# A change to a kernel

A Trainium2 kernel in raw Bass. Each change is traced through the code before it is run; then its result is given, and at the end why.

## The inputs

From the reference program:

~~~python
kernel_name = 'mk_sandwich_d4_jaxref_r8_0198a7'
~~~

The reference program's inputs, by name, type and shape:

~~~text
L0_attn_x: float32 [8, 256, 128]
L0_attn_w_q: float32 [128, 1024]
L0_attn_w_k: float32 [128, 1024]
L0_attn_w_v: float32 [128, 2048]
L0_attn_w_a: float32 [128, 16]
L0_attn_w_b: float32 [128, 16]
L0_attn_w_g: float32 [128, 2048]
L0_attn_w_out: float32 [2048, 128]
L0_attn_A_log: float32 [16]
L0_attn_dt_bias: float32 [16]
L0_attn_conv_q: float32 [1024, 4]
L0_attn_conv_k: float32 [1024, 4]
L0_attn_conv_v: float32 [2048, 4]
L0_attn_norm_w: float32 [128]
L0_ffn_wqkv: float32 [2, 128, 1536]
L0_ffn_q_scale: float32 [2, 64]
L0_ffn_k_scale: float32 [2, 64]
L0_ffn_wo: float32 [2, 512, 128]
L0_ffn_ln_g: float32 [2, 128]
L0_ffn_ln_b: float32 [2, 128]
L0_ffn_w1: float32 [2, 128, 682]
L0_ffn_b1: float32 [2, 682]
L0_ffn_w2: float32 [2, 341, 128]
L0_ffn_b2: float32 [2, 128]
L1_attn_W1_q: float32 [64, 256]
L1_attn_W2_q: float32 [64, 256]
L1_attn_W1_k: float32 [64, 128]
L1_attn_W2_k: float32 [64, 128]
L1_attn_Wv: float32 [128, 128]
L1_attn_bv: float32 [128]
L1_attn_Wo: float32 [128, 128]
L1_attn_bo: float32 [128]
L1_ffn_w1_w: float32 [512, 128]
L1_ffn_w1_s: float32 [512]
L1_ffn_w2_w: float32 [512, 128]
L1_ffn_w2_s: float32 [512]
L1_ffn_h1_w: float32 [512, 512]
L1_ffn_h1_s: float32 [512]
L1_ffn_h2_w: float32 [512, 512]
L1_ffn_h2_s: float32 [512]
L1_ffn_w3_w: float32 [128, 512]
L1_ffn_w3_s: float32 [128]
L2_attn_Wq: float32 [128, 1024]
L2_attn_Wk: float32 [128, 1024]
L2_attn_Wv: float32 [128, 1024]
L2_attn_Wo: float32 [1024, 128]
L2_ffn_gate_W: float32 [128, 8]
L2_ffn_gate_b: float32 [8]
L2_ffn_expert_W: float32 [8, 128, 128]
L2_ffn_expert_b: float32 [8, 128]
L3_attn_ln1_w: float32 [128]
L3_attn_ln1_b: float32 [128]
L3_attn_ln2_w: float32 [128]
L3_attn_ln2_b: float32 [128]
L3_attn_m1_W_in: float32 [512, 128]
L3_attn_m1_conv_w: float32 [256, 4]
L3_attn_m1_conv_b: float32 [256]
L3_attn_m1_W_xp: float32 [136, 256]
L3_attn_m1_W_dt: float32 [256, 8]
L3_attn_m1_dt_b: float32 [256]
L3_attn_m1_A_log: float32 [256, 64]
L3_attn_m1_D: float32 [256]
L3_attn_m1_W_out: float32 [128, 256]
L3_attn_m2_W_in: float32 [512, 128]
L3_attn_m2_conv_w: float32 [256, 4]
L3_attn_m2_conv_b: float32 [256]
L3_attn_m2_W_xp: float32 [136, 256]
L3_attn_m2_W_dt: float32 [256, 8]
L3_attn_m2_dt_b: float32 [256]
L3_attn_m2_A_log: float32 [256, 64]
L3_attn_m2_D: float32 [256]
L3_attn_m2_W_out: float32 [128, 256]
L3_ffn_w_gate: int32 [384, 128]
L3_ffn_w_up: int32 [384, 128]
L3_ffn_w_down: int32 [128, 384]
~~~

## The kernel

This version passes the check below. Parts that the changes do not touch are left out, as marked.

~~~python
from contextlib import ExitStack
import concourse.bass as bass
from concourse import mybir
F32 = mybir.dt.float32
BF16 = mybir.dt.bfloat16
I32 = mybir.dt.int32
ALU = mybir.AluOpType
ACT = mybir.ActivationFunctionType
AXX = mybir.AxisListType.X
P = 128
B, T, D = 8, 256, 128
NT = B * T // P
TPB = T // P
# ... lines 14 to 18 left out
        sb = lambda name, shape, dt=F32: ctx.enter_context(nc.sbuf_tensor(name, shape, dt))
        self.banks = ctx.enter_context(nc.psum_tensor("banks", [P, 8, 512], F32))
        self.bank = [self.banks[:, i, :] for i in range(8)]
        self.X = sb("residual", [P, NT, D])
        self.Y = sb("block_out", [P, NT, D])
        self.HT = sb("norm_featmajor", [P, B, PAD + T])
        self.H = sb("norm", [P, NT, D])
        self.ident = sb("ident", [P, P])
# ... lines 27 to 33 left out
    def sb(self, name, shape, dt=F32):
        return self.ctx.enter_context(self.nc.sbuf_tensor(f"{name}_{self.id}", shape, dt))
# ... lines 36 to 48 left out
def across(ap, n):
    return ap.unsqueeze(1).to_broadcast([ap.shape[0], n, *ap.shape[1:]])
# ... lines 51 to 72 left out
def layer_norm_steps(nc, dve, src, stats, mv, rstd, var_ready, rstd_ready, r, apply):
    HALF = NT // 2
    for half in range(2):
# ... lines 76 to 82 left out
        cols = slice(half * HALF, (half + 1) * HALF)
# ... lines 84 to 88 left out
def normalise(k, add_y=False, make_ht=True, src=None, affine=None, norm=True, meanwhile=None):
# ... lines 90 to 92 left out
    with Part(k) as p:
# ... lines 94 to 97 left out
        H = k.H
# ... lines 99 to 102 left out
        with nc.Block() as block:
# ... lines 104 to 108 left out
            def _(pool):
                nc.gpsimd.memset(half[:], -0.5)
                pool.drain()
                for n in range(2 * rounds):
                    cols = slice(n % 2 * NT // 2, (n % 2 + 1) * NT // 2)
# ... lines 114 to 179 left out
        normalise(k, add_y, meanwhile=weights)
# ... lines 181 to 249 left out
        normalise(k, add_y, meanwhile=weights)
# ... lines 251 to 289 left out
def lay_out_experts(i, d, np):
    E = 8
# ... lines 292 to 297 left out
def ffn_experts(k, add_y):
# ... lines 299 to 301 left out
    with Part(k) as p:
# ... lines 303 to 305 left out
        S, M, W, V = (p.sb(n, [P, NT, E]) for n in ("score", "mask", "weight", "tmp"))
# ... lines 307 to 309 left out
        AT = p.sb("weighted_act", [P, 2, E, D])
# ... lines 311 to 330 left out
        normalise(k, add_y, meanwhile=weights)
# ... lines 332 to 489 left out
def flash_attn(k, add_y):
# ... lines 491 to 493 left out
    HG = 4
    NP = H // HG
    with Part(k) as p:
# ... lines 497 to 502 left out
        S = p.sb("probs", [P, 2, 2, HG, T])
        SW = p.sb("weighted", [P, 2, HG, T])
        PT = p.sb("weighted_keymajor", [P, 2, HG * TPB, P])
        OT = p.sb("heads_out_featmajor", [P, 2, CB, T])
# ... lines 507 to 541 left out
        normalise(k, add_y, meanwhile=weights)
        with nc.Block() as block:
            @block.tensor
            def _(pe):
                pe.wait_ge(loaded, 96)
                def project(b, slot, n, i, o):
                    if i == 0:
                        pe.wait_ge(xb_ready, b + 1)
                    if n < 8:
                        for h in range(2):
                            c = n % 4 * 2 + h
                            mm = nc.tensor.matmul(o[:, h * T:(h + 1) * T], w["qk"[n // 4]][:, c * P:(c + 1) * P], xb[:, slot],
                                                  start=True, stop=True)
                    else:
                        t, h = (n - 8) // 2, (n - 8) % 2
                        mm = nc.tensor.matmul(o, xb[:, slot, t * P:(t + 1) * P], w["v"][:, h * 512:(h + 1) * 512],
# ... lines 558 to 563 left out
                def score(b, slot, j, u):
# ... lines 565 to 568 left out
                    for h in range(HG):
                        c, r = (j * HG + h) // 2, h % 2 * DK
                        mm = nc.tensor.matmul(k.bank[2 * u + h % 2][:, h // 2 * T:(h // 2 + 1) * T],
# ... lines 572 to 574 left out
                def turn(b, slot, j, u):
# ... lines 576 to 579 left out
                    for h in range(HG):
                        for kt in range(TPB):
                            at = h * TPB + kt
                            mm = nc.tensor.transpose(k.bank[4 + at // 4][:, at % 4 * P:(at % 4 + 1) * P],
                                                     SW[:, u, h, kt * P:(kt + 1) * P], k.ident[:])
                    mm.then_inc(turned, 1)
                def last_projection(slot, parts):
                    for n in parts:
                        t, c = n // CB, n % CB
                        mm = nc.tensor.matmul(k.bank[6][:, 256 + t * D:256 + (t + 1) * D], OT[:, slot, c, t * P:(t + 1) * P],
                                              wo[:, c, :], start=c == 0, stop=c == CB - 1)
                    return mm
                def values(b, slot, j, u):
# ... lines 593 to 596 left out
                    for h in range(HG):
                        hd = j * HG + h
                        at = h % 2 * 2 + h // 2
                        for kt in range(TPB):
                            mm = nc.tensor.matmul(k.bank[6][h % 2 * DK:(h % 2 + 1) * DK, h // 2 * P:(h // 2 + 1) * P],
                                                  v2[:, slot, kt, hd * DK:(hd + 1) * DK], PT[:, u, at * TPB + kt, :],
                                                  start=kt == 0, stop=kt == TPB - 1)
                    if u == 1 and j % 2 == 0 and not (isinstance(b, int) and b == 0):
                        mm = last_projection(1 - slot, range(4 * j, 4 * j + 8))
# ... lines 606 to 659 left out
                def out(b, slot, j, u):
                    act.wait_ge(heads, (b * NP + j) * 2 + u + 1)
                    if j == 2 and u == 1 and not (isinstance(b, int) and b == 0):
                        out_block(b - 1)
                    nc.scalar.activation(OT[:, slot, 2 * j:2 * j + 2, u * P:(u + 1) * P],
                                         k.bank[6][:, 0:2 * P].rearrange("p (c t) -> p c t", t=P), ACT.Copy).then_inc(heads_out, 1)
# ... lines 666 to 773 left out
def plucker_attn(k, add_y):
# ... lines 775 to 779 left out
    with Part(k) as p:
# ... lines 781 to 785 left out
        HALF, STEP = H // 2, P + DH
# ... lines 787 to 794 left out
        E = p.sb("probs", [P, 2, 4, T + P])
        rsum = p.sb("rsum", [P // 2, 2, T])
        OT = p.sb("heads_out_featmajor", [P, T])
# ... lines 798 to 801 left out
        ot_ready, final, done = (p.sem(n) for n in ("ot_ready", "final", "done"))
# ... lines 803 to 810 left out
        normalise(k, add_y, meanwhile=weights)
        with nc.Block() as block:
            @block.tensor
            def _(pe):
                pe.wait_ge(loaded, 80)
                def out_of(pe, b, g):
# ... lines 817 to 822 left out
                    for r in range(4):
                        h = 4 * g + r
                        first, last = h % HALF == 0, h % HALF == HALF - 1
# ... lines 826 to 909 left out
            def _(dve):
# ... lines 911 to 946 left out
                def spread(b):
                    if not (isinstance(b, int) and b == 0):
                        dve.wait_ge(heads, b * G)
                    for t in range(TPB):
                        for a in range(2):
                            cols = slice(a * P // 2, (a + 1) * P // 2)
# ... lines 953 to 1068 left out
def window_attention_layer(k, l, add_y):
    nc, H, DK, HALF = k.nc, 8, 64, 32
    CB, HG, NU, W0, W1 = H * DK // P, 4, 2, P, 192
    with Part(k) as p:
# ... lines 1073 to 1082 left out
        S = p.sb("scores", [P, 2, HG, W0 + W1])
        E = p.sb("probs", [P, 2, HG, W0 + T])
# ... lines 1085 to 1088 left out
        OT = p.sb("heads_out_featmajor", [P, CB, T])
# ... lines 1090 to 1119 left out
        with nc.Block() as block:
            @block.tensor
            def _(pe):
# ... lines 1123 to 1181 left out
                def turn_out(b, u):
                    pe.wait_ge(q["heads_out"], b * NU + u + 1)
                    for n in range(2 * TPB):
                        c, t = 2 * u + n // TPB, n % TPB
                        i = nc.tensor.transpose(k.bank[7][:, n * P:(n + 1) * P], O[:, t, c * P:(c + 1) * P], k.ident[:])
                    i.then_inc(q["o_turned"], 1)
# ... lines 1188 to 1218 left out
            def _(act):
                def move_v(b):
                    act.wait_ge(q["read_out"], b * TPB + TPB)
                    after(act, "heads", b * NU)
                    nc.scalar.activation(v[:], raw[:, :, 2, :], ACT.Copy).then_inc(q["v_moved"], 1)
                def read_out(b, t):
# ... lines 1225 to 1228 left out
                    nc.scalar.activation(raw[:, t], k.banks[:, 4:7, :], ACT.Copy).then_inc(q["read_out"], 1)
                def copy_turned(b, n):
                    act.wait_ge(q["turned"], b * 4 + n + 1)
                    nc.scalar.activation(qkT[:, n // 2, :, 0:P], k.bank[n].rearrange("p (c t) -> p c t", c=CB),
                                         ACT.Copy).then_inc(q["t_act"], 1)
# ... lines 1234 to 1242 left out
                def copy_probs(b, u):
                    for n in (0, 1):
                        act.wait_ge(q["p_turned"], (b * NU + u) * 3 + n + 1)
                        nc.scalar.activation(ET[:, u, 4 * n:4 * n + 4, :], k.bank[TB + n].rearrange("p (a t) -> p a t", t=P),
                                             ACT.Copy).then_inc(q["pt_act"], 1)
                def copy_out(b, u):
                    act.wait_ge(q["o_turned"], b * NU + u + 1)
                    nc.scalar.activation(OT[:, 2 * u:2 * u + 2, :], k.bank[7].rearrange("p (c t) -> p c t", t=T),
                                         ACT.Copy).then_inc(q["ot_ready"], 1)
# ... lines 1252 to 1271 left out
            def _(pool):
# ... lines 1273 to 1280 left out
                def front(b):
# ... lines 1282 to 1288 left out
                    for t in range(TPB):
                        pool.wait_ge(q["normed"], b * TPB + t + 1)
                        for a in range(2):
                            g.tensor_tensor(qk[:, t, a], qn[:, t, a], across(tab[:, t, a, 0, :], H), ALU.mult).then_inc(q["turned_part"], 1)
# ... lines 1293 to 1296 left out
            def _(dve):
# ... lines 1298 to 1351 left out
                def out(b, u):
                    dve.wait_ge(q["heads"], b * NU + u + 1)
                    vv.reciprocal(rs[:, u], rs[:, u])
                    dve.drain()
                    for t in range(TPB):
                        i = vv.tensor_tensor(O[:, t, u * 256:(u + 1) * 256].rearrange("p (h d) -> p h d", d=DK),
                                             hout[:, t], over(rs[:, u, :, t], DK), ALU.mult)
                    i.then_inc(q["heads_out"], 1)
                def add_y(b):
                    dve.wait_ge(q["final"], b + 1)
                    y = k.Y[:, bass.ds(b * TPB, TPB), :]
                    vv.tensor_tensor(y, k.bank[7][:, 0:TPB * D].rearrange("p (t d) -> p t d", d=D), y, ALU.add).then_inc(q["y_added"], 1)
                    dve.drain()
# ... lines 1365 to 1393 left out
def window_ffn_layer(k, l):
    nc, KB, CH = k.nc, 3, 512
    NCH, bpc = B * T // CH, CH // T
    with Part(k) as p:
# ... lines 1398 to 1409 left out
        with nc.Block() as block:
# ... lines 1411 to 1435 left out
            def _(dve):
                dve.sem_inc(out, 1)
# ... lines 1438 to 1440 left out
                with dve.Fori(0, NCH) as c:
                    for ob in range(KB):
                        dve.wait_ge(gated, c * KB + ob + 1)
                        nc.vector.scalar_tensor_tensor(out=hid[:, ob, :], in0=k.bank[ob], scalar=b1[:, 0, ob:ob + 1],
                                                       in1=gate[:, ob, :], op0=ALU.add, op1=ALU.mult).then_inc(prod, 1)
                    dve.wait_ge(down, c + 1)
                    y = k.Y[:, bass.ds(c * (CH // P), CH // P), :]
                    nc.vector.tensor_tensor(y, k.bank[6].rearrange("p (t d) -> p t d", d=D), y, ALU.add).then_inc(out, 1)
# ... lines 1449 to 1466 left out
def gated_delta(k, add_y):
    normalise(k, add_y)
    nc, H, DK, DV, HG = k.nc, 16, 64, 128, 4
    NG = H // HG
    NQ = B * NG
    KD, VD = H * DK, H * DV
    TH = NT * H
    LAG, DEPTH, RING, BK, BLOCKS = 2, 4, 4, 16, 8
    with Part(k) as p:
        wq, wk, wv = p.sb("wq", [P, KD]), p.sb("wk", [P, KD]), p.sb("wv", [P, VD])
        wg, wout = p.sb("wg", [P, VD]), p.sb("wout", [P, H, D])
        tri, hide, ident = p.sb("tri", [P, 2, P]), p.sb("hide", [P, P], BF16), p.sb("ident_bf16", [P, P], BF16)
# ... lines 1479 to 1481 left out
        delta_prologue(k, p, dict(wq=wq, wk=wk, wv=wv, wg=wg, wout=wout, tri=tri, hide=hide, ident=ident, merge=merge,
                                  halves=halves, taps=taps, expo=expo, g=g, nbeta=nbeta, lam=lam, nlam=nlam, dlast=dlast))
        qk, v = p.sb("qk", [P, RING, 4, T]), p.sb("v", [P, RING, TPB, HG, DV])
        AT, PT = p.sb("A_turned", [P, RING, TPB, HG, P]), p.sb("QK_turned", [P, RING, TPB, HG, P])
# ... lines 1486 to 1489 left out
        sse, rn = p.sb("norms", [P, RING, TPB, 2 * HG]), p.sb("norm_powers", [P, RING, TPB, 2 * HG])
        snb, sp, rq2 = (p.sb(n, [P, RING, TPB, HG]) for n in ("minus_beta_k", "beta_k", "q_power"))
        Tm, TT = p.sb("inv", [P, 2, TPB, HG, P]), p.sb("inv_turned", [P, 2, TPB, HG, P])
        step4, step5, step6 = (p.sb(f"steps{l}", [P, TPB, HG, P]) for l in (4, 5, 6))
        N, U = p.sb("blocks", [64, BK, BK]), p.sb("blocks_inv", [64, BK, BK])
# ... lines 1495 to 1505 stand in the diff
        def wait(eng, name, n):
            if isinstance(n, int) and n <= 0:
                return
            eng.wait_ge(q[name], n)
        def quads(eng, step, start):
            at = lambda b, hg: (b * NG + hg, b, hg)
            start()
            for s in range(NG):
                step(*[at(0, s - n) if s >= n else None for n in range(DEPTH)])
            with eng.Fori(1, B) as b:
                for s in range(NG):
# ... lines 1517 to 1526 stand in the diff
            @block.sync
            def _(sp_):
                def step(a, x1, x2, x3):
                    if a is not None:
                        qa, b, hg = a
                        wait(sp_, "AP", 2 * qa + 2)
                        for r in range(BLOCKS):
                            rows = slice(r * BK, (r + 1) * BK)
                            sp_.dma_start(blocks[0, r].rearrange("l j i -> j l i"),
                                          AT[rows, hg, :, :, rows].rearrange("j c h i -> j (c h) i")).then_inc(q["passed"], 16)
                        wait(sp_, "passed", 16 * BLOCKS * (qa + 1))
                        wait(sp_, "inverted", qa)
                        sp_.dma_start(N[:], blocks[0].rearrange("r l j i -> (r l) j i")).then_inc(q["there"], 16)
                        wait(sp_, "inverted", qa + 1)
                        wait(sp_, "zeroed", qa + 1)
                        sp_.dma_start(blocks[1].rearrange("r l j i -> (r l) j i"), U[:]).then_inc(q["passing"], 16)
                        wait(sp_, "passing", 16 * (qa + 1))
                        for r in range(BLOCKS):
                            rows = slice(r * BK, (r + 1) * BK)
                            sp_.dma_start(TT[rows, hg % 2, :, :, rows].rearrange("j c h i -> j (c h) i"),
                                          blocks[1, r].rearrange("l j i -> j l i")).then_inc(q["back"], 16)
                quads(sp_, step, lambda: None)
            @block.tensor
            def _(pe):
                mm, tr = nc.tensor.matmul, nc.tensor.transpose
                hd = lambda bank, h: k.bank[bank][:, h * P:(h + 1) * P]
                part = lambda h: slice(h % 2 * 64, h % 2 * 64 + 64)
                def project(a, n):
                    qa, b, hg = a
                    if n < 2:
                        wait(pe, "vtok", 2 * qa - 1 + n)
# ... lines 1558 to 1569 stand in the diff
                    x = k.HT[:, bass.ds(b, 1), PAD:].rearrange("p a t -> p (a t)")
                    for m in range(2):
                        i = mm(k.bank[4 + n % 2][:, m * T:(m + 1) * T], w[:, (first + m) * P:(first + m + 1) * P], x,
                               start=True, stop=True)
                    i.then_inc(q["proj"], 1)
                def decays(a, c):
# ... lines 1576 to 1578 left out
                    mm(k.bank[6 + c], tri[:, 1, :], flat(rD[:, c]), start=True, stop=False)
                    mm(k.bank[6 + c], ident[:], across(hide[:], HG), start=False, stop=True).then_inc(q["Dps"], 1)
                def sum_squares(a):
# ... lines 1582 to 1584 left out
                    for c in range(TPB):
                        for n in range(4):
                            i = mm(k.bank[6][:, c * 8 + n * 2:c * 8 + n * 2 + 2], sq[:, n, c * P:(c + 1) * P], halves[:],
# ... lines 1588 to 1594 left out
                def products(a, c):
# ... lines 1596 to 1601 left out
                    pe.sem_inc(q["through_pe"], 1)
                    cols = slice(c * P, (c + 1) * P)
# ... lines 1604 to 1608 left out
                def turn_v(a, c):
                    qa = a[0]
                    wait(pe, "gate", 2 * (qa - LAG) + c + 1)
                    if c == 0:
                        wait(pe, "silu_v", qa + 1)
                        wait(pe, "conv", 4 * qa + 3)
                    else:
                        wait(pe, "conv", 4 * qa + 4)
                    for h in range(HG):
                        i = tr(hd(4 + c, h), vT[:, h, c * P:(c + 1) * P], k.ident[:])
                    i.then_inc(q["vturn"], 1)
                def merge_y(e, l, c):
# ... lines 1621 to 1625 left out
                        wait(pe, "z", 2 * qe)
                    elif l == 1:
                        wait(pe, "T32", qe + 1)
                    else:
# ... lines 1630 to 1638 stand in the diff
                    s = (16, 32, 64)[l]
                    wait(pe, "Ystep", 6 * qe + 2 * l + c + 1)
# ... lines 1641 to 1657 stand in the diff
                def solve(e, c):
                    qe, b, hg = e
                    wait(pe, "TTc", 4 * qe + 2 + c + 1)
                    if c == 0:
                        wait(pe, "vtok", 2 * qe + 1)
                    else:
                        wait(pe, "w1", qe + 1)
                    for h in range(HG):
                        i = mm(hd(c, h), TT[:, hg % 2, c, h, :], v[:, hg, c, h, :], start=True, stop=True)
                    i.then_inc(q["dps"], 1)
                def outputs(e, c):
# ... lines 1669 to 1672 left out
                    for h in range(HG):
                        i = mm(hd(2, h), PT[:, hg, c, h, :], v[:, hg, c, h, :], start=True, stop=True)
                    i.then_inc(q["Ops"], 1)
                def state(e):
                    qe, b, hg = e
                    wait(pe, "wd", qe + 1)
                    for n in range(2):
                        i = mm(k.bank[1][:, n * 256:(n + 1) * 256], ktok[:, hg, n, :],
                               wd[:, 2 * n:2 * n + 2, :].rearrange("p h d -> p (h d)"), start=True, stop=True)
                    i.then_inc(q["Sps"], 1)
                def from_state(e):
                    qe, b, hg = e
                    wait(pe, "S", qe + 1)
                    wait(pe, "TTc", 4 * qe + 4)
                    pe.sem_inc(q["through_pe"], 1)
                    for w in range(2):
                        for h in range(HG):
                            n = h // 2
                            i = mm(k.bank[h % 2 * 3][:, w * 256 + n * P:w * 256 + (n + 1) * P], qk[part(h), hg, 2 - 2 * w + n, P:],
                                   S[part(h), n, :], start=True, stop=True)
                    i.then_inc(q["KSQS"], 1)
                def turn_y(a, e, c):
                    qe = e[0]
                    wait(pe, "y", 2 * qe + c + 1)
                    if c == 0:
                        wait(pe, "gate", 2 * qe + 1)
                        if a is not None:
                            wait(pe, "vtok", 2 * a[0] + 1)
                    elif a is not None:
                        wait(pe, "conv", 4 * a[0] + 1)
# ... lines 1703 to 1722 stand in the diff
                    if x3:
                        turn_y(x1, x3, 0)
                    if x1:
                        turn_v(x1, 1)
                    if x2:
                        merge_y(x2, 0, 0)
                        merge_y(x2, 0, 1)
                        merge_t(x2, 0, 0)
                        merge_t(x2, 0, 1)
# ... lines 1732 to 1739 stand in the diff
                    if x0:
                        project(x0, 1)
                    if x3:
                        turn_y(x0, x3, 1)
                    if x2:
                        merge_t(x2, 1, 0)
                        merge_t(x2, 1, 1)
# ... lines 1747 to 1753 stand in the diff
                        merge_t(x2, 2, 0)
                    if x0:
                        sum_squares(x0)
                    if x2:
# ... lines 1758 to 1773 left out
                        solve(x2, 1)
                        project_gate(x0, x2, 1)
                    if x0:
                        turn_v(x0, 0)
# ... lines 1778 to 1783 stand in the diff
                def tap3(a, n):
                    qa, b, hg = a
                    wait(act, "proj", 4 * qa + n + 1)
# ... lines 1787 to 1791 left out
                    act.sem_inc(q["through_act"], 1)
                    first = (hg * 2, 8 + hg * 2, 16 + hg * 4, 18 + hg * 4)[n]
                    for m in range(2):
                        dst = (qk[:, hg, m], qk[:, hg, 2 + m], vT[:, m], vT[:, 2 + m])[n]
                        i = fn(dst, k.bank[4 + n % 2][:, m * T:(m + 1) * T], ACT.Identity, scale=taps[:, first + m, 3:4])
                    i.then_inc(q["tap3"], 1)
                def exp_decay(a, c):
                    qa = a[0]
                    wait(act, "Dps", 2 * qa + c + 1)
                    fn(flat(Dm[:, c]), k.bank[6 + c], ACT.Exp).then_inc(q["Dexp"], 1)
                def silu_qk(a):
                    qa, b, hg = a
                    wait(act, "conv", 4 * qa + 2)
                    wait(act, "ssps", qa)
                    x = qk[:, hg].rearrange("p n t -> p (n t)")
                    fn(x, x, ACT.Silu).then_inc(q["silu_qk"], 1)
                def square_qk(a):
# ... lines 1809 to 1812 left out
                    fn(sq[:].rearrange("p n t -> p (n t)"), x, ACT.Square).then_inc(q["sq"], 1)
                def silu_v(a):
                    wait(act, "conv", 4 * a[0] + 4)
                    x = vT[:].rearrange("p n t -> p (n t)")
                    fn(x, x, ACT.Silu).then_inc(q["silu_v"], 1)
                def copy_k(a):
                    qa, b, hg = a
                    wait(act, "kturn", qa + 1)
                    fn(ktok[:, hg].rearrange("p n t -> p (n t)"), k.bank[7][:, 0:2 * P], ACT.Copy).then_inc(q["ktok"], 1)
                def copy_v(a, c):
                    qa, b, hg = a
                    wait(act, "vturn", 2 * qa + c + 1)
                    wait(act, "rn", qa + 1)
                    act.sem_inc(q["through_act"], 1)
                    for h in range(HG):
                        i = fn(v[:, hg, c, h, :], k.bank[4 + c][:, h * P:(h + 1) * P], ACT.Identity,
                               scale=rn[:, hg, c, HG + h:HG + h + 1])
                    i.then_inc(q["vtok"], 1)
# ... lines 1831 to 1838 stand in the diff
                    wait(act, "y", 2 * (qe - 1) + c + 1)
                    fn(flat(gate[:, c]), k.bank[4 + c], ACT.Silu).then_inc(q["gate"], 1)
                def scale_z(e, c):
# ... lines 1842 to 1844 left out
                    act.sem_inc(q["through_act"], 1)
                    for h in range(HG):
                        i = fn(v[:, hg, c, h, :], k.bank[c][:, h * P:(h + 1) * P], ACT.Identity, scale=sp[:, hg, c, h:h + 1])
                    i.then_inc(q["z"], 1)
                def copy_o(e):
                    qe, b, hg = e
                    wait(act, "Ops", 2 * qe + 1)
                    wait(act, "wd", qe + 1)
                    act.sem_inc(q["through_act"], 1)
                    fn(flat(v[:, hg, 0]), k.bank[2], ACT.Copy)
                    wait(act, "osum", 2 * qe)
                    fn(flat(sqo[:]), k.bank[2], ACT.Square).then_inc(q["O0"], 1)
                def square_o(e):
# ... lines 1858 to 1860 left out
                    fn(flat(sqo[:]), flat(v[:, hg, 1]), ACT.Square).then_inc(q["Osq"], 1)
# ... lines 1862 to 1868 left out
                def copy_y(e, c):
                    qe = e[0]
                    wait(act, "yTps", 2 * qe + c + 1)
                    fn(flat(yT[:, c]), k.bank[4], ACT.Copy).then_inc(q["yT"], 1)
# ... lines 1873 to 1913 left out
            def _(pool):
                tt = nc.gpsimd.tensor_tensor
                def alone():
                    pool.sem_inc(q["through_pool"], 1)
                def col(x, e, c):
                    return x[:, bass.ds(e[1] * (TPB * H) + e[2] * HG + c * H, HG)]
                def mask_g(a):
                    qa = a[0]
                    for c in range(TPB):
                        wait(pool, "Dps", 2 * (qa - 1) + c + 1)
                        alone()
                        tt(rD[:, c], across(tri[:, 0, :], HG), over(col(g, a, c), P), ALU.mult).then_inc(q["rD"], 1)
                def zero(a):
# ... lines 1927 to 1929 left out
                    nc.gpsimd.memset(TT[:, hg % 2], 0.0).then_inc(q["zeroed"], 1)
                def invert(a):
                    qa = a[0]
                    wait(pool, "there", 16 * (qa + 1))
                    wait(pool, "back", 16 * BLOCKS * qa)
# ... lines 1935 to 1946 left out
                    i.then_inc(q["inverted"], 1)
                def norm_powers(a):
# ... lines 1949 to 1951 left out
                    tt(rn[:, hg].rearrange("p c h -> p (c h)"), sse[:, hg].rearrange("p c h -> p (c h)"), expo[:],
                       ALU.pow).then_inc(q["rn"], 1)
                def weigh(e):
# ... lines 1955 to 1958 left out
                    tt(wd[:], v[:, hg, 0], over(col(dlast, e, 0), DV), ALU.mult).then_inc(q["wd"], 1)
                def gate_y(e, c):
# ... lines 1961 to 1970 left out
                    tt(v[:, hg, c], v[:, hg, c], gate[:, c], ALU.mult).then_inc(q["y"], 1)
                def step(x0, x1, x2, x3):
                    if x0:
                        mask_g(x0)
                    if x3:
                        weigh(x3)
                    if x1:
                        norm_powers(x1)
                    if x3:
                        gate_y(x3, 0)
                    if x1:
                        zero(x1)
                    if x3:
                        gate_y(x3, 1)
                    if x1:
                        invert(x1)
                quads(pool, step, lambda: pool.wait_ge(q["ready"], 2))
            @block.vector
            def _(dve):
# ... lines 1990 to 2001 stand in the diff
                    return x[:, bass.ds(e[1] * (TPB * H) + (e[2] * HG + c * H + h), 1)]
                def load_x(a):
                    qa, b, hg = a
                    wait(dve, "gps", 2 * (qa - LAG))
                    dve.sem_inc(q["through_dve"], 1)
                    vv.tensor_copy(xb[:], k.HT[:, bass.ds(b, 1), PAD:].rearrange("p a t -> p (a t)")).then_inc(q["xb"], 1)
                def conv(a, n):
                    qa, b, hg = a
                    wait(dve, "tap3", 4 * qa + n + 1)
                    first = (hg * 2, 8 + hg * 2, 16 + hg * 4, 18 + hg * 4)[n]
                    for j in (2, 1, 0):
                        back = 3 - j
                        for m in range(2):
                            dst = (qk[:, hg, m], qk[:, hg, 2 + m], vT[:, m], vT[:, 2 + m])[n]
                            i = stt(out=dst[:, back:], in0=k.bank[4 + n % 2][:, m * T:(m + 1) * T - back],
                                    scalar=taps[:, first + m, j:j + 1], in1=dst[:, back:], op0=ALU.mult, op1=ALU.add)
                        if j:
                            dve.drain()
                    i.then_inc(q["conv"], 1)
# ... lines 2021 to 2027 left out
                def turn_16(e):
                    qe, b, hg = e
                    wait(dve, "back", 16 * BLOCKS * (qe + 1))
                    wait(dve, "Yps", 6 * (qe - 1))
                    dve.sem_inc(q["through_dve"], 1)
# ... lines 2033 to 2039 left out
                def add_4(e, c):
# ... lines 2041 to 2043 left out
                    tt(t, packed(2 + c, 16), t, ALU.add).then_inc(q["TT4"], 1)
                def step_5(e, c):
# ... lines 2046 to 2048 left out
                    vv.tensor_copy(step5[96:128, c, :, 64:96], y[96:128, :, 1, :]).then_inc(q["Ystep"], 1)
                def turn_64(e):
                    qe, b, hg = e
                    wait(dve, "TTc", 4 * qe + 2)
                    vv.transpose(Tm[32:64, hg % 2, :, :, 0:32].rearrange("p c h t -> p (c h) t"),
                                 TT[0:32, hg % 2, :, :, 32:64].rearrange("p c h t -> p (c h) t")).then_inc(q["T64"], 1)
                def step_6(e, c):
                    wait(dve, "Yps", 6 * e[0] + 4 + c + 1)
                    vv.tensor_copy(step6[64:128, c, :, 0:64], packed(c, 64)[64:128, :, 0, :]).then_inc(q["Ystep"], 1)
# ... lines 2058 to 2072 left out
                def mask_products(a, c):
# ... lines 2074 to 2077 left out
                    dve.sem_inc(q["through_dve"], 1)
# ... lines 2079 to 2086 left out
                def subtract_memory(e):
                    qe, b, hg = e
                    wait(dve, "KSQS", qe + 1)
                    wait(dve, "vtok", 2 * qe + 2)
                    dve.sem_inc(q["through_dve"], 1)
                    for h in range(HG):
                        ks = k.bank[h % 2 * 3][:, h // 2 * P:(h // 2 + 1) * P]
                        i = stt(out=v[:, hg, 1, h, :], in0=ks, scalar=col(nlam, e, 1, h), in1=v[:, hg, 1, h, :],
                                op0=ALU.mult, op1=ALU.add)
                    i.then_inc(q["w1"], 1)
                def add_o(e):
                    qe, b, hg = e
                    wait(dve, "Ops", 2 * qe + 2)
                    dve.sem_inc(q["through_dve"], 1)
# ... lines 2101 to 2104 left out
                    tt(v[:, hg, 1], k.bank[2].rearrange("p (h t) -> p h t", h=HG), v[:, hg, 1], ALU.add).then_inc(q["O1"], 1)
                def sum_o(e, c):
                    qe, b, hg = e
                    wait(dve, "O0" if c == 0 else "Osq", qe + 1)
                    vv.tensor_reduce(os_[:, c], sqo[:], AXX, ALU.add)
                    dve.drain()
# ... lines 2111 to 2122 stand in the diff
                    if x2:
                        step_4(x2, 0)
                    if x3:
                        sum_o(x3, 1)
                    if x2:
                        step_4(x2, 1)
                        add_4(x2, 0)
# ... lines 2130 to 2137 stand in the diff
                        step_5(x2, 0)
                        step_5(x2, 1)
                    if x0:
                        conv(x0, 1)
                    if x2:
                        turn_64(x2)
                        step_6(x2, 0)
                    if x0:
# ... lines 2146 to 2152 stand in the diff
                        conv(x0, 3)
                        mask_products(x0, 0)
                    if x2:
                        subtract_memory(x2)
                        sum_o(x2, 0)
                    if x0:
                        mask_products(x0, 1)
                    if x1:
                        turn_16(x1)
# ... lines 2162 to 2167 stand in the diff
    with Part(k) as own:
        z, e, u, l, r = (own.sb(n, [P, NT, H]) for n in ("z", "e", "u", "l", "r"))
        hide, nw = own.sb("hide_f32", [P, P]), own.sb("norm_w", [P, 1])
        names = ("small", "rest", "ab", "z", "exped", "u", "logged", "alog", "g", "cum", "lam")
# ... lines 2172 to 2174 left out
        with nc.Block() as block:
            @block.sync
            def _(sp):
# ... lines 2178 to 2182 left out
                for n in ("wq", "wk", "wv", "wg", "wout", "merge", "halves", "taps", "expo"):
# ... lines 2184 to 2212 left out
            def _(dve):
# ... lines 2214 to 2216 left out
                v.tensor_tensor(z[:], ab[:, :, 0:H], across(al[:, 1, :], NT), ALU.add).then_inc(q["z"], 1)
# ... lines 2218 to 2238 left out
                v.tensor_copy(m["ident"][:], k.ident[:])
# ... lines 2240 to 2242 left out
def lay_out_mamba(i, d, np):
    E, N, R = 2 * D, 64, D // 16
# ... lines 2245 to 2269 left out
        normalise(k, add_y, meanwhile=weights)
# ... lines 2271 to 2279 left out
def add_norm_to_input(k, p, affine):
# ... lines 2281 to 2284 left out
    with nc.Block() as block:
        @block.gpsimd
        def _(pool):
            nc.gpsimd.memset(half[:], -0.5)
            pool.drain()
            for n in range(2):
                cols = slice(n * NT // 2, (n + 1) * NT // 2)
                pool.wait_ge(var_ready, n + 1)
                nc.gpsimd.tensor_tensor(rstd[:, cols], rstd[:, cols], half[:, cols], ALU.pow).then_inc(rstd_ready, 1)
# ... lines 2294 to 2306 left out
SCH = 512
# ... lines 2308 to 2322 left out
    m["wout"] = p.sb("w_out", [P, SE, D])
    return m
def mamba_inputs(k, m, mem):
# ... lines 2326 to 2328 left out
    with Part(k) as p:
# ... lines 2330 to 2339 left out
        with nc.Block() as block:
# ... lines 2341 to 2374 left out
            def _(act):
                act.wait_ge(q["loaded"], 112)
                for blk in (0, 1):
                    if blk == 1:
                        act.wait_ge(q["conved"], 1)
                    for c in range(SNC):
                        act.wait_ge(q["proj"], blk * 4 + c + 1)
                        nc.scalar.activation(xsrc[:, 2 * c:2 * c + 2, :], k.bank[blk * 4 + c].rearrange("p (b t) -> p b t", b=2),
                                             ACT.Copy).then_inc(q["xp_out"], 1)
# ... lines 2384 to 2402 left out
            def _(dve):
# ... lines 2404 to 2424 left out
                for c in range(SNC):
                    cols = slice(c * SCH, (c + 1) * SCH)
# ... lines 2427 to 2445 left out
                    v.tensor_copy(dtlo[:, cols], k.bank[c % 2 * 4 + 3][0:R, :]).then_inc(q["bc_read"], 1)
# ... lines 2447 to 2469 left out
def mamba_scan(k, m, mem):
# ... lines 2471 to 2473 left out
    with Part(k) as p:
# ... lines 2475 to 2500 left out
        with nc.Block() as block:
            @block.tensor
            def _(pe):
                pe.wait_ge(q["zeroed"], 1)
                def row(c, n, part, which, bank, ready):
                    cols = bass.ds(c * SCH, SCH)
# ... lines 2507 to 2545 left out
            def _(act):
# ... lines 2547 to 2550 left out
                def decay(c, n, s):
                    act.wait_ge(q["scanned"], c * SN + n + 3)
                    act.sem_inc(q["through_act"], 1)
# ... lines 2554 to 2558 left out
                def copy_b(c, n, s):
                    act.wait_ge(q["b_ready"], c * SN + n + 1)
                    act.wait_ge(q["dbx_ready"], c * SN + n + 1)
                    nc.scalar.activation(bsb[:, s, :], k.bank[BBANK], ACT.Copy).then_inc(q["bsb_ready"], 1)
# ... lines 2563 to 2589 left out
                    pool.sem_inc(q["through_pool"], 1)
# ... lines 2591 to 2597 left out
                    pool.sem_inc(q["through_pool"], 1)
# ... lines 2599 to 2684 left out
        normalise(k, add_y=True, make_ht=False)
# ... lines 2686 to 2719 left out
~~~

## The check

Each version is built for the chip and then run in the instruction-level simulator with its race detector on. The run must end, and the outputs must be finite and agree with the reference within bounds. A version can fail by a data race, a semaphore race, a deadlock, NaN or inf, wrong values, a read of memory that it has not written, or a refusal by the build. The simulator fills memory that was never written with NaN and refuses most reads of bytes that still belong to an earlier tile.

## Change 1, to the kernel above

~~~diff
--- before.py
+++ after.py
@@ -1495,11 +1495,12 @@
         tmp = p.sb("block_products", [64, BK, BK])
         wd, S = p.sb("weighted", [P, HG, DV]), p.sb("state", [P, 2, DV])
         gate, yT = p.sb("gate", [P, TPB, HG, DV]), p.sb("y_featmajor", [P, TPB, HG, P])
+        acc = p.sb("batch_out_featmajor", [P, T])
         sqo, os_, of = p.sb("out_squares", [P, HG, DV]), p.sb("out_norms", [P, TPB, HG]), p.sb("out_factors", [P, TPB, HG])
         names = ("ready", "proj", "Dps", "Yps", "TTps", "ssps", "kturn", "gps", "dps", "Ops", "Sps", "KSQS", "kkq", "vturn", "yTps",
                  "fin", "tap3", "Dexp", "silu_qk", "sq", "silu_v", "gate", "TTc", "z", "S", "vtok", "ktok", "yT", "Osq", "O0",
                  "xb", "conv", "T16", "Ystep", "TT4", "T32", "T64", "ss", "sp", "AP", "w1", "O1", "osum", "done", "rD", "zeroed",
-                 "inverted", "passed", "passing", "rn", "wd", "y", "there", "back", "through_pe", "through_pool", "through_act", "through_dve")
+                 "inverted", "passed", "passing", "rn", "wd", "y", "yturn", "yout", "there", "back", "through_pe", "through_pool", "through_act", "through_dve")
         q = {n: p.sem(n) for n in names}
         flat = lambda a: a.rearrange("p h t -> p (h t)")
         blocks = nc.dram_tensor("delta_blocks", (2, BLOCKS, TPB * HG, BK, BK), F32).ap()
@@ -1517,10 +1518,15 @@
                     step(*[at(b, s - n) if s >= n else at(b - 1, s - n + NG) for n in range(DEPTH)])
             for s in range(DEPTH - 1):
                 step(*[at(B - 1, NG + s - n) if n > s else None for n in range(DEPTH)])
+        def first(x):
+            return isinstance(x[1], int) and x[1] == 0
         def even(a, s):
             return a.rearrange("p h (n two s) -> p h n two s", two=2, s=s)[:, :, :, 0, :]
         def odd(a, s):
             return a.rearrange("p h (n two s) -> p h n two s", two=2, s=s)[:, :, :, 1, :]
+        def halves_of(a, s):
+            a = a.rearrange("p (n two s) -> p n two s", two=2, s=s)
+            return a[:, :, 0, :], a[:, :, 1, :]
         def packed(bank, s):
             return k.bank[bank][:, 0:HG * 64].rearrange("p (h n s) -> p h n s", h=HG, s=s)
         with nc.Block() as block:
@@ -1558,12 +1564,13 @@
                     if n == 0:
                         wait(pe, "yT", 2 * (qa - LAG - 1) + 1)
                     elif n == 1:
-                        wait(pe, "done", 2 * (qa - LAG - 1) + 1)
+                        if hg == NG - 1:
+                            wait(pe, "yout", b)
                     elif n == 2:
                         wait(pe, "yT", 2 * (qa - LAG))
                         wait(pe, "conv", 4 * qa + 1)
                     else:
-                        wait(pe, "done", 2 * (qa - LAG))
+                        wait(pe, "done", qa - LAG)
                         wait(pe, "conv", 4 * qa + 2)
                     pe.sem_inc(q["through_pe"], 1)
                     w, first = ((wq, hg * 2), (wk, hg * 2), (wv, hg * 4), (wv, hg * 4 + 2))[n]
@@ -1630,9 +1637,18 @@
                         wait(pe, "T64", qe + 1)
                     pe.sem_inc(q["through_pe"], 1)
                     for h in range(HG):
-                        i = mm(k.bank[c][:, h * 64:(h + 1) * 64].rearrange("p (n s) -> p n s", s=s), AT[:, hg, c, h, :],
-                               Tm[:, hg % 2, c, h, :].rearrange("p (n two s) -> p n two s", two=2, s=s)[:, :, 0, :],
-                               start=True, stop=True)
+                        cols = slice(h * 64, (h + 1) * 64)
+                        t = Tm[:, hg % 2, c, h, :]
+                        if l == 0:
+                            i = mm(k.bank[c][:, cols].rearrange("p (n s) -> p n s", s=s), AT[:, hg, c, h, :], halves_of(t, s)[0],
+                                   start=True, stop=True)
+                        elif l == 1:
+                            for n in range(2):
+                                r = slice(64 * n, 64 * n + 64)
+                                i = mm(k.bank[c][r, h * 64 + 32 * n:h * 64 + 32 * n + 32], AT[r, hg, c, h, r], t[r, 64 * n:64 * n + 32],
+                                       start=True, stop=True)
+                        else:
+                            i = mm(k.bank[c][64:128, cols], AT[0:64, hg, c, h, 64:], t[0:64, 0:64], start=True, stop=True)
                     i.then_inc(q["Yps"], 1)
                 def merge_t(e, l, c):
                     qe, b, hg = e
@@ -1641,17 +1657,28 @@
                     if l == 2:
                         wait(pe, "TTc", 4 * qe + c + 1)
                     for h in range(HG):
-                        i = mm(k.bank[2 + c][:, h * 64:(h + 1) * 64].rearrange("p (n s) -> p n s", s=s),
-                               (step4, step5, step6)[l][:, c, h, :],
-                               TT[:, hg % 2, c, h, :].rearrange("p (n two s) -> p n two s", two=2, s=s)[:, :, 1, :],
-                               start=True, stop=True)
+                        cols = slice(h * 64, (h + 1) * 64)
+                        t = TT[:, hg % 2, c, h, :]
+                        if l == 0:
+                            i = mm(k.bank[2 + c][:, cols].rearrange("p (n s) -> p n s", s=s), step4[:, c, h, :], halves_of(t, s)[1],
+                                   start=True, stop=True)
+                        elif l == 1:
+                            for n in range(2):
+                                r = slice(64 * n, 64 * n + 64)
+                                i = mm(k.bank[2 + c][r, h * 64 + 32 * n:h * 64 + 32 * n + 32], step5[r, c, h, r],
+                                       t[r, 64 * n + 32:64 * n + 64], start=True, stop=True)
+                        else:
+                            i = mm(k.bank[2 + c][0:64, cols], step6[64:, c, h, 0:64], t[64:, 64:], start=True, stop=True)
                     i.then_inc(q["TTps"], 1)
                 def project_gate(a, e, c):
                     qe, b, hg = e
                     if a is not None:
                         wait(pe, "conv", 4 * a[0] + 3 + c)
                     else:
-                        wait(pe, "yT" if c == 0 else "done", 2 * qe)
+                        if c == 0:
+                            wait(pe, "yT", 2 * qe)
+                        else:
+                            wait(pe, "done", qe)
                     wait(pe, "xb", b + 1)
                     pe.sem_inc(q["through_pe"], 1)
                     mm(k.bank[4 + c], xb[:, c * P:(c + 1) * P], wg[:, hg * 512:(hg + 1) * 512], start=True, stop=True).then_inc(q["gps"], 1)
@@ -1703,20 +1730,26 @@
                     for h in range(HG):
                         i = tr(hd(4, h), v[:, e[2], c, h, :], k.ident[:])
                     i.then_inc(q["yTps"], 1)
-                def out(a, e, c):
+                def out(a, x1, e):
                     qe, b, hg = e
-                    wait(pe, "yT", 2 * qe + c + 1)
-                    if c == 0:
+                    wait(pe, "yT", 2 * qe + 2)
+                    if a is not None:
+                        wait(pe, "conv", 4 * a[0] + 2)
+                    else:
                         wait(pe, "gate", 2 * qe + 2)
-                        if a is not None:
-                            wait(pe, "vtok", 2 * a[0] + 2)
-                    else:
-                        wait(pe, "done", 2 * qe + 1)
-                        if a is not None:
-                            wait(pe, "conv", 4 * a[0] + 2)
+                        if x1 is not None:
+                            wait(pe, "vtok", 2 * x1[0] + 2)
                     for h in range(HG):
-                        i = mm(k.bank[5][:, 0:D], yT[:, c, h, :], wout[:, hg * HG + h, :], start=h == 0, stop=h == HG - 1)
+                        i = mm(k.bank[5][:, 0:T].rearrange("p (c t) -> p c t", c=TPB), wout[:, hg * HG + h, :], yT[:, :, h, :],
+                               start=h == 0, stop=h == HG - 1)
                     i.then_inc(q["fin"], 1)
+                def turn_out(x1, b):
+                    wait(pe, "done", (b + 1) * NG)
+                    if x1 is not None:
+                        wait(pe, "vtok", 2 * x1[0] + 2)
+                    for t in range(TPB):
+                        i = tr(k.bank[5][:, t * P:(t + 1) * P], acc[:, t * P:(t + 1) * P], k.ident[:])
+                    i.then_inc(q["yturn"], 1)
                 def step(x0, x1, x2, x3):
                     if x0:
                         decays(x0, 0)
@@ -1732,8 +1765,8 @@
                     if x0:
                         project(x0, 0)
                         decays(x0, 1)
-                    if x3:
-                        out(x1, x3, 0)
+                    if x3 and x3[2] == 0 and not first(x3):
+                        turn_out(x1, x3[1] - 1)
                     if x2:
                         merge_y(x2, 1, 0)
                         merge_y(x2, 1, 1)
@@ -1747,7 +1780,7 @@
                     if x0:
                         project(x0, 2)
                     if x3:
-                        out(x0, x3, 1)
+                        out(x0, x1, x3)
                     if x2:
                         merge_y(x2, 2, 0)
                         merge_y(x2, 2, 1)
@@ -1778,6 +1811,7 @@
                     if x2:
                         outputs(x2, 1)
                 quads(pe, step, lambda: pe.wait_ge(q["ready"], 2))
+                turn_out(None, B - 1)
             @block.scalar
             def _(act):
                 fn = nc.scalar.activation
@@ -1831,8 +1865,13 @@
                 def copy_t(e, l, c):
                     qe, b, hg = e
                     wait(act, "TTps", 6 * qe + 2 * l + c + 1)
-                    s = (16, 32, 64)[l]
-                    fn(odd(TT[:, hg % 2, c], s), packed(2 + c, s), ACT.Copy).then_inc(q["TTc"], 1)
+                    if l == 1:
+                        t = packed(2 + c, 32)
+                        fn(TT[0:32, hg % 2, c, :, 32:64], t[0:32, :, 0, :], ACT.Copy)
+                        i = fn(TT[64:96, hg % 2, c, :, 96:128], t[64:96, :, 1, :], ACT.Copy)
+                    else:
+                        i = fn(TT[0:64, hg % 2, c, :, 64:128], packed(2 + c, 64)[0:64, :, 0, :], ACT.Copy)
+                    i.then_inc(q["TTc"], 1)
                 def silu_gate(e, c):
                     qe = e[0]
                     wait(act, "gps", 2 * qe + c + 1)
@@ -1990,12 +2029,10 @@
                 vv = nc.vector
                 tt, stt = vv.tensor_tensor, vv.scalar_tensor_tensor
                 def start():
-                    vv.memset(k.Y[:], 0.0)
                     vv.memset(Tm[:], 0.0)
                     vv.memset(step4[:], 0.0)
                     vv.memset(tmp[:], 0.0)
-                    for s in (step5, step6):
-                        vv.tensor_copy(s[:].rearrange("p c h t -> p (c h) t"), across(k.ident[:], TPB * HG))
+                    vv.memset(step5[:], 0.0)
                     dve.drain()
                     vv.engine_nop().then_inc(q["ready"], 2)
                 def col(x, e, c, h):
@@ -2111,12 +2148,19 @@
                     tt(os_[:, c], os_[:, c], rq2[:, hg, c], ALU.mult)
                     dve.drain()
                     vv.tensor_scalar_add(os_[:, c], os_[:, c], 1e-5).then_inc(q["osum"], 1)
-                def add_y(e, c):
+                def add_y(e):
                     qe, b, hg = e
-                    wait(dve, "fin", 2 * qe + c + 1)
+                    wait(dve, "fin", qe + 1)
+                    y = k.bank[5][:, 0:T]
+                    if hg == 0:
+                        i = vv.tensor_copy(acc[:], y)
+                    else:
+                        i = tt(acc[:], y, acc[:], ALU.add)
+                    i.then_inc(q["done"], 1)
+                def copy_out(b):
+                    wait(dve, "yturn", b + 1)
                     dve.sem_inc(q["through_dve"], 1)
-                    y = k.Y[:, bass.ds(b * TPB + c, 1), :].rearrange("p a d -> p (a d)")
-                    tt(y, k.bank[5][:, 0:D], y, ALU.add).then_inc(q["done"], 1)
+                    vv.tensor_copy(k.Y[:, bass.ds(b * TPB, TPB), :].rearrange("p a d -> p (a d)"), k.bank[5][:, 0:T]).then_inc(q["yout"], 1)
                 def step(x0, x1, x2, x3):
                     if x0 and x0[2] == LAG:
                         load_x(x0)
@@ -2130,8 +2174,8 @@
                         add_4(x2, 1)
                         dve.drain()
                         turn_blocks(x2, "T32")
-                    if x3:
-                        add_y(x3, 0)
+                    if x3 and x3[2] == 0 and not first(x3):
+                        copy_out(x3[1] - 1)
                     if x0:
                         conv(x0, 0)
                     if x2:
@@ -2146,7 +2190,7 @@
                         conv(x0, 2)
                         norms(x0)
                     if x3:
-                        add_y(x3, 1)
+                        add_y(x3)
                     if x2:
                         step_6(x2, 1)
                     if x0:
@@ -2162,6 +2206,7 @@
                     if x2:
                         add_o(x2)
                 quads(dve, step, start)
+                copy_out(B - 1)
 def delta_prologue(k, p, m):
     nc, H, TH = k.nc, 16, NT * 16
     wab, al = p.sb("wab", [P, 2 * H]), p.sb("alog_dtbias", [P, 2, H])
~~~

### Trace

1. Hunks in order.
- Allocations: `acc` [P, T] is new; semaphores `yturn` and `yout` are new.
- Helpers `first` and `halves_of`.
- PE `project`: n==1 waits `yout` only at hg 3; n==3 waits `done` at qa-LAG.
- `merge_y`/`merge_t`: levels 1 and 2 become 64-row matmuls on banks 0/1 and 2/3.
- `project_gate`: tail wait on `done` is qe.
- `out`: one feature-major group [D, T] in bank 5. `turn_out`: transposes `acc` into bank 5.
- PE `step`: `turn_out` takes the place of `out(…,0)`; one `out` after `project(x0,2)`; a final `turn_out`.
- ACT `copy_t`: partial copies into TT.
- DVE `start`: no memset of Y, step5 zeroed, step6 not initialised.
- DVE `add_y`, `copy_out`, their places in `step`, and a final `copy_out`.

2. Space. `acc` costs T*4 = 1024 bytes per partition. The part is large, but several allocations (1479-1481, 1486-1489) are left out, so no total can be formed. Two more semaphores are few against the 256 on the core, of which some are reserved, though that total is not shown either. A small unresolved risk remains.

3. `project` n==1: has the wait protecting bank 5 from `turn_v(x1,1)` gone? The old `done` wait carried vtok by way of `out`. The kept line `wait(pe, "vtok", 2 * qa - 1 + n)` gives 2*qa for n=1, and x1 has index qa-1, whose `copy_v(…,1)` raises vtok to 2*(qa-1)+2 = 2*qa. That read of bank 5 is therefore finished. The kept wait closes it.

4. `yout`. `turn_out` runs when x3 has hg 0 and b ≥ 1. In that step x0 = (b, 3), as x0 leads by three. `turn_out(x1, b-1)` is issued before `project(x0,1)`, and `copy_out(b-1)` raises `yout` to b. The wait is `yout` ≥ b. At b=0 it is skipped as an integer ≤ 0, and no turn occurs. At b=1, s=3: yout ≥ 1, from batch 0. At b=7: yout ≥ 7, from batch 6; the last turn is after the loop with no later project. Exact.

5. Bank 5 through one middle step, x0=qa, x3=qa-3. `turn_v(x1,1)` follows gate 2*(x1-2)+2; the copy gives vtok. `turn_out` waits that vtok. `project(x0,1)` is covered by steps 3 and 4. `out` waits conv 4*qa+2, which conv(x0,1) raises after waiting tap3, so both readers are done. `add_y` reads and raises done to qa-2. `project(x0,3)` waits done ≥ qa-LAG = qa-2, and conv 4*qa+2. `project_gate(…,1)` waits conv 4*qa+4. Every reuse has a wait on the last reader.

6. Drain steps, x0 None. s=0: x1=(7,3), x2=(7,2), x3=(7,1). `out` waits gate 2*qe+2, from the project_gate of the previous step, and vtok for x1. s=1 and s=2 have no x1, so no turn_v. `project_gate(None,x2,1)` waits done ≥ qe; x3 = qe-1 raises done to qe. The final `turn_out(None,7)` waits done ≥ 32 = B*NG, which the last `add_y` raises. Closed.

7. `acc` accesses. hg 0 writes it by `tensor_copy`, so no stale or NaN bytes enter; hg 1 to 3 add. Is the read-modify-write ordered on VectorE, given that the Trainium skill (VectorE page) says a DRAIN after an operation does not itself make same-engine read-after-write safe? Between two `add_y` calls lies `sum_o(x3,1)` with its explicit `dve.drain()` and many waits, in drain steps too. PE reads `acc` after done. The next hg 0 overwrite comes after `copy_out` has waited yturn on the same engine. Closed.

8. Deadlock over the new placement? DVE meets `copy_out` before `conv(x0,0)`. PE meets `turn_out` after project(x0,0) and decays(x0,1); it needs done from the preceding step and vtok from ACT. The old first `add_y`/`out` pair sat at the same two places with the same vtok wait. Later DVE runs conv(x0,1), turn_64, step_6(x2,0), conv(x0,2), norms, `add_y`. norms needs sum_squares, issued after `out`, merge_y level 2 and merge_t(2,0); these need conv(x0,1), T64 and step_6(x2,0), all before norms on DVE, and yT from ACT. No cycle appears in printed lines.

9. `out` values. wout[:, head, :] is [DV, D] and yT[:, :, h, :] is [DV, 2, 128], giving 256 columns in one bank, one group with start at h=0. Result [d, t]. The transposes give [t, d] at columns t*128, and `copy_out` stores them at Y tiles 2b and 2b+1. Eight batches times two tiles cover all 16, so the removed memset of Y is not missed. Does a later copy_y overwrite yT too early? It waits on transposes issued after `out`; the TensorE page says matmuls complete in program order. Closed.

10. Level 1 mathematics. step5 loses its identity; step_5 fills [96:128, 64:96], and the line presumably filling [32:64, 0:32] is left out (2046-2048). merge_t n=0 yields rows 0:32 = step5[32:64,0:32]^T times TT[32:64,32:64], formerly added to a TT block that `zero` had cleared. `copy_t` writes only TT[0:32,…,32:64] and TT[64:96,…,96:128]; the diagonal blocks stay in TT. PSUM columns: n=1 lands at h*64+32, read as `t[64:96, :, 1, :]`. Agreement.

11. Level 2. merge_y writes [64:128] of bank c, read by step_6 at the same rows. step6 is read only at [64:, …, 0:64], exactly what step_6 writes, so dropping its initialisation leaves no NaN read. Tm[0:64,0:64] has its [32:64,0:32] block from turn_64. The result goes to TT[0:64, 64:128]. Correct.

12. Row tiles: tiles (0,0) and (64,64) write one bank in level 1. Is that a PSUM conflict? The skill's PSUM page quotes AWS that different row tiles may not write one bank at once, while its measurements put the collision at bank × quadrant. Here partitions 0-63 and 64-127 are disjoint quadrants, so the measured collision does not apply; the quoted AWS rule still leaves some doubt. Operands start at partition 0 or 64 consistently, and lhsT and rhs share rows.

13. `copy_t` counts: the unsignalled first copy at level 1 precedes the signalled one on strict-FIFO ScalarE; `copy_v` signals its last instruction in the same manner. TTc still rises 4 per item, matching 4*qe+2 and 4*qe+4. `first`, `yturn` and `fin` (one per item) agree with their waits.

14. Weighing: no printed line gives a fault. The riskiest new access is `turn_out`/`copy_out` sharing bank 5, closed by `wait(pe, "yout", b)` at hg 3 with the kept vtok wait. Residual risks are the two row tiles in one bank and the unseen space total. The forecast is a pass.

Verdict before the run: it passes the check (chance of passing: 82 in 100).

### Result

The version failed with a data race.

~~~text
PsumBankConflict: PSUM bank conflict (core 0): PE WRITE(banks) and the earlier Activation READ(banks) both use PSUM bank 4, partitions 0-31, and nothing orders them: the earlier instruction is Activation instruction #1404 and engine PE is only synchronized with Activation instructions through #1399.
Prior Instruction I-3306 : ACT Activation wait:S[yTps_3]>=59 out=[dt.float32@y_featmajor_3_set:[[1024, 128], [1, 512]]] in=[dt.float32@banks_set+2048:[[4096, 128], [1, 512]], 0, 1, 0] func=ActivationFunctionType.Copy  update:S[yT_3]++1
Current Instruction I-2237 :  PE Matmult wait:S[y_3]>=60 out=[dt.float32@banks_set+2048:[[4096, 128], [1, 128]]] in=[dt.float32@ident_set:[[128, 128], [1, 128]], dt.float32@v_3_set+1536:[[4096, 128], [1, 128]]] start_tensor_calc=True stop_tensor_calc=True is_transpose=True tile_size=(128, 128) tile_position=(0, 0) 
~~~

## Trying a fix

The PE transpose waits for y at 60, so it is `turn_y(None, x3, 1)` with qe 29. It writes bank 4. The earlier Activation read waits for yTps at 59, so it is `copy_y(x3, 0)` of the same item, and nothing orders the two. While x0 exists, `turn_y` waits for conv 4*a[0]+1; that follows `project(x0, 0)`, which waited for yT 2*qe+1. Item 29 is the first drain item: x0 is None and `turn_y` waits only for y. Formerly `out(x1, x3, 0)`, issued between the two transposes, waited for yT 2*qe+1; the change moved that wait behind the second transpose, as 2*qe+2 in the single `out`. A repair must put yT 2*qe+1 before `tr(hd(4, h), …)`. The `else` of `turn_y` serves all three drain items and restores no second output group.

~~~diff
--- before.py
+++ after.py
@@ -1728,4 +1728,6 @@
                     elif a is not None:
                         wait(pe, "conv", 4 * a[0] + 1)
+                    else:
+                        wait(pe, "yT", 2 * qe + 1)
                     for h in range(HG):
                         i = tr(hd(4, h), v[:, e[2], c, h, :], k.ident[:])
~~~

For items 29 to 31, `copy_y(x3, 0)` raises yT to 2*qe+1 before the second transpose may write bank 4. The old PE stream waited for the same count earlier in the step, so a cycle is unlikely. No allocation or semaphore is added. The other drain reuses keep waits on gate, vtok, yT 2*qe and done. What remains is a hidden fault in the last two drain steps or in the values, since the run stopped before them. Chance of passing: 88 in 100.

The patched version passed the check.

The run bears out the missing order, which the message reports for item 29 and the printed code repeats for items 30 and 31, and shows that nothing hidden behind it fails the check; the patched version was not run on a chip. The patch cures the fault: it adds one necessary wait where `a` is None at c=1. It gives up the overlap of the second transpose block with `copy_y(e, 0)`, which was never safe, and keeps the single `out`. The printed code shows no other place to mend.

## Why change 1 failed

The rule that decides the case is in the Trainium skill's PSUM page: a TensorE write and a ScalarE read of one bank × quadrant must be ordered. Before the change, the c=0 wait inside `out` supplied that order in the drain steps. On a chip an overlap gives `PSUM_COLLISION`, and the colliding read mostly returns wrong data. Even an early write that does not coincide with the read could replace unread values (not run).

The trace in hindsight. No step visited bank 4. Step 1 recorded "`turn_out` takes the place of `out(…,0)`" without listing the waits that left with the old call. Step 5 followed bank 5 only. Step 6 did walk the drain steps with x0 None, but checked `out`, `project_gate` and `turn_out`, not `turn_y`, whose second call had no branch for a None `a`; its "Closed" holds for bank 5, not for the drain steps as a whole.

Step 9 asked whether the buffer yT was overwritten early, not whether the bank it is copied from was. Step 14's "no printed line gives a fault" was therefore wrong: the guard `elif a is not None` and the deleted wait are both printed. Step 12's doubt over row tiles is not what the message reports, and the patched version keeps those matmuls and passes the check.

To carry over. When a call between two uses of one PSUM bank is removed or moved, list each wait it carried and find what now orders the next write after the last read. Repeat this for the drain steps, where optional arguments are None and guarded waits vanish.
